# Early edge batches gathered from raw input rows and layer-normalised on chip, with the constant setup reordered around them

A Trainium2 kernel in raw Bass, reviewed for correctness before it was run.

## The reference

~~~python
import numpy as np
import jax
import jax.numpy as jnp
def _softmax(x, axis=-1):
    return jax.nn.softmax(x, axis=axis)
def _gelu(x):
    return jax.nn.gelu(x, approximate=True)
def _silu(x):
    return jax.nn.silu(x)
def _sigmoid(x):
    return jax.nn.sigmoid(x)
def _layernorm(x, axis=-1, eps=1e-05):
    m = jnp.mean(x, axis=axis, keepdims=True)
    v = jnp.var(x, axis=axis, keepdims=True)
    return (x - m) / jnp.sqrt(v + eps)
def _scatter_add(tgt, idx, src, axis=0):
    return tgt.at[idx].add(src)
def _segment_sum(src, seg, n):
    return jax.ops.segment_sum(src, seg, n)
kernel_name = 'mk_gps_d1_gnn_r8_3ffd64'
def setup_inputs(seed: int=0):
    np.random.seed(seed)
    _w = jnp.asarray
    def _rec_inputs():
        import jax
        import jax.numpy as jnp
        _gk = jax.random.key(seed)
        x = -0.0002117 + 1 * jax.random.normal(jax.random.fold_in(_gk, 1), (6250, 256), jnp.float32)
        _s = jax.random.randint(jax.random.fold_in(_gk, 2), (50000,), 0, 6250, jnp.int32)
        _d = jax.random.randint(jax.random.fold_in(_gk, 3), (50000,), 0, 6250, jnp.int32)
        _loop = jnp.arange(6250, dtype=jnp.int32)
        src = jnp.concatenate([_s, _d, _loop])
        dst = jnp.concatenate([_d, _s, _loop])
        _o = jnp.argsort(dst, stable=True)
        src = src[_o]
        dst = dst[_o]
        edge_weight = jax.random.uniform(jax.random.fold_in(_gk, 12), (106250,), jnp.float32, 0.0, 1)
        return (x, src, dst, edge_weight)
    x, src, dst, edge_weight = _rec_inputs()
    def _L0_gnn_setup():
        import jax, jax.numpy as jnp
        import numpy as np
        N_NODES = 12500
        N_EDGES = 200000
        D_IN = 256
        D_OUT = 256
        key = jax.random.key(seed)
        k1, k2, k3, k4, k5 = jax.random.split(key, 5)
        x = jax.random.normal(k1, (N_NODES, D_IN), dtype=jnp.float32)
        edge_src = jax.random.randint(k2, (N_EDGES,), 0, N_NODES, dtype=jnp.int32)
        edge_dst = jax.random.randint(k3, (N_EDGES,), 0, N_NODES, dtype=jnp.int32)
        edge_val = jax.random.uniform(k4, (N_EDGES,), dtype=jnp.float32)
        stdv = 1.0 / np.sqrt(D_OUT)
        weight = jax.random.uniform(k5, (D_IN, D_OUT), dtype=jnp.float32, minval=-stdv, maxval=stdv)
        return {'x': x, 'edge_src': edge_src, 'edge_dst': edge_dst, 'edge_val': edge_val, 'weight': weight}
    _L0_gnn_all = _L0_gnn_setup()
    _L0_gnn_in = {k: v for k, v in _L0_gnn_all.items() if k in ('weight',)}
    del _L0_gnn_all
    def _L0_mix_setup():
        import jax, jax.numpy as jnp
        import numpy as np
        HEADS = 8
        DIM_HEAD = 64
        EPS = 1e-05
        def _inst_norm_lastdim(t):
            mu = jnp.mean(t, axis=-1, keepdims=True)
            var = jnp.mean(jnp.square(t - mu), axis=-1, keepdims=True)
            return (t - mu) * jax.lax.rsqrt(var + EPS)
        key = jax.random.key(seed)
        k1, k2, k3, k4 = jax.random.split(key, 4)
        b, n, dim = (4, 1024, 256)
        inner = HEADS * DIM_HEAD
        x = jax.random.normal(k1, (b, n, dim), dtype=jnp.float32)
        Wqkv = jax.random.normal(k2, (3 * inner, dim), dtype=jnp.float32) * (1.0 / np.sqrt(dim))
        Wout = jax.random.normal(k3, (dim, inner), dtype=jnp.float32) * (1.0 / np.sqrt(inner))
        bout = jax.random.normal(k4, (dim,), dtype=jnp.float32) * 0.01
        return {'x': x, 'Wqkv': Wqkv, 'Wout': Wout, 'bout': bout}
    _L0_mix_all = _L0_mix_setup()
    _L0_mix_in = {k: v for k, v in _L0_mix_all.items() if k in ('Wqkv', 'Wout', 'bout')}
    del _L0_mix_all
    def _L0_ffn_setup():
        import jax, jax.numpy as jnp
        import numpy as np
        B, S, H, F, E, K = (8, 512, 256, 512, 16, 2)
        EPS = 1e-05
        key = jax.random.key(seed)
        ks = jax.random.split(key, 9)
        sc = 0.02
        return {'x': jax.random.normal(ks[0], (B, S, H), dtype=jnp.float32), 'gate_w': jax.random.normal(ks[1], (H, E), dtype=jnp.float32) * sc, 'gate_b': jnp.zeros((E,), dtype=jnp.float32), 'w1': jax.random.normal(ks[2], (E, H, F), dtype=jnp.float32) * sc, 'b1': jnp.zeros((E, F), dtype=jnp.float32), 'w2': jax.random.normal(ks[3], (E, F, H), dtype=jnp.float32) * sc, 'b2': jnp.zeros((E, H), dtype=jnp.float32), 'gamma': jnp.ones((H,), dtype=jnp.float32), 'beta': jnp.zeros((H,), dtype=jnp.float32)}
    _L0_ffn_all = _L0_ffn_setup()
    _L0_ffn_in = {k: v for k, v in _L0_ffn_all.items() if k in ('gate_w', 'gate_b', 'w1', 'b1', 'w2', 'b2', 'gamma', 'beta')}
    del _L0_ffn_all
    return {'x': x, 'src': src, 'dst': dst, 'edge_weight': edge_weight, 'L0_gnn_weight': _L0_gnn_in['weight'], 'L0_mix_Wqkv': _L0_mix_in['Wqkv'], 'L0_mix_Wout': _L0_mix_in['Wout'], 'L0_mix_bout': _L0_mix_in['bout'], 'L0_ffn_gate_w': _L0_ffn_in['gate_w'], 'L0_ffn_gate_b': _L0_ffn_in['gate_b'], 'L0_ffn_w1': _L0_ffn_in['w1'], 'L0_ffn_b1': _L0_ffn_in['b1'], 'L0_ffn_w2': _L0_ffn_in['w2'], 'L0_ffn_b2': _L0_ffn_in['b2'], 'L0_ffn_gamma': _L0_ffn_in['gamma'], 'L0_ffn_beta': _L0_ffn_in['beta']}
def reference(x, src, dst, edge_weight, L0_gnn_weight, L0_mix_Wqkv, L0_mix_Wout, L0_mix_bout, L0_ffn_gate_w, L0_ffn_gate_b, L0_ffn_w1, L0_ffn_b1, L0_ffn_w2, L0_ffn_b2, L0_ffn_gamma, L0_ffn_beta):
    import jax
    import jax.numpy as jnp
    def _L0_gnn_ref(x, edge_src, edge_dst, edge_val, weight):
        import jax, jax.numpy as jnp
        import numpy as np
        N_NODES = 12500
        N_EDGES = 200000
        D_IN = 256
        D_OUT = 256
        msgs = x[edge_src] * edge_val[:, None]
        agg = jax.ops.segment_sum(msgs, edge_dst, num_segments=x.shape[0])
        return agg @ weight
    def _L0_mix_ref(x, Wqkv, Wout, bout):
        import jax, jax.numpy as jnp
        import numpy as np
        HEADS = 8
        DIM_HEAD = 64
        EPS = 1e-05
        def _inst_norm_lastdim(t):
            mu = jnp.mean(t, axis=-1, keepdims=True)
            var = jnp.mean(jnp.square(t - mu), axis=-1, keepdims=True)
            return (t - mu) * jax.lax.rsqrt(var + EPS)
        b, n, dim = x.shape
        qkv = jnp.einsum('bnc,fc->bnf', x, Wqkv)
        q, k, v = jnp.split(qkv, 3, axis=-1)
        def to_heads(t):
            return t.reshape(b, n, HEADS, DIM_HEAD).transpose(0, 2, 1, 3)
        q, k, v = (to_heads(q), to_heads(k), to_heads(v))
        k = _inst_norm_lastdim(k)
        v = _inst_norm_lastdim(v)
        dots = jnp.einsum('bhnd,bhne->bhde', k, v)
        out = jnp.einsum('bhnd,bhde->bhne', q, dots) / n
        out = out.transpose(0, 2, 1, 3).reshape(b, n, HEADS * DIM_HEAD)
        return jnp.einsum('bnf,cf->bnc', out, Wout) + bout
    def _L0_ffn_ref(x, gate_w, gate_b, w1, b1, w2, b2, gamma, beta):
        import jax, jax.numpy as jnp
        import numpy as np
        B, S, H, F, E, K = (8, 512, 256, 512, 16, 2)
        EPS = 1e-05
        gate_logits = x @ gate_w + gate_b
        topk_vals, topk_idx = jax.lax.top_k(gate_logits, K)
        topk_w = jax.nn.softmax(topk_vals, axis=-1)
        h = jax.nn.relu(jnp.einsum('bsh,ehf->bsef', x, w1) + b1)
        expert_out = jnp.einsum('bsef,efh->bseh', h, w2) + b2
        sel = jnp.take_along_axis(expert_out, topk_idx[:, :, :, None], axis=2)
        moe = jnp.sum(topk_w[..., None] * sel, axis=2)
        y = x + moe
        mu = jnp.mean(y, axis=-1, keepdims=True)
        var = jnp.var(y, axis=-1, keepdims=True)
        return (y - mu) / jnp.sqrt(var + EPS) * gamma + beta
    xn = _layernorm(x, axis=-1)
    x = x + _L0_gnn_ref(xn, src, dst, edge_weight, L0_gnn_weight) + _L0_mix_ref(xn[None], L0_mix_Wqkv, L0_mix_Wout, L0_mix_bout)[0]
    x = x + _L0_ffn_ref(_layernorm(x, axis=-1)[None], L0_ffn_gate_w, L0_ffn_gate_b, L0_ffn_w1, L0_ffn_b1, L0_ffn_w2, L0_ffn_b2, L0_ffn_gamma, L0_ffn_beta)[0]
    return x
_drawn_inputs = setup_inputs
def setup_inputs(seed=0):
    import zlib
    import numpy as np
    out = dict(_drawn_inputs(seed))
    spreads = {'L0_ffn_gate_b': (0.0, 0.317),
     'L0_ffn_b1': (0.0, 0.8),
     'L0_ffn_b2': (0.0, 0.302),
     'L0_ffn_gamma': (1.0, 0.2),
     'L0_ffn_beta': (0.0, 0.1)}
    factors = {'L0_mix_bout': 8.0}
    for name, (base, spread) in spreads.items():
        noise = np.random.default_rng([zlib.crc32(name.encode()), seed]).standard_normal(out[name].shape)
        drawn = base * np.exp(spread * noise) if base else spread * noise
        out[name] = jnp.asarray(drawn.astype(out[name].dtype))
    for name, factor in factors.items():
        out[name] = (out[name] * factor).astype(out[name].dtype)
    return out
~~~

## The kernel before

This version passed the check below.

Parts that the change does not touch are left out, as marked.

~~~python
from contextlib import ExitStack
import concourse.bass as bass
from concourse import mybir
F32 = mybir.dt.float32
I32 = mybir.dt.int32
U32 = mybir.dt.uint32
ALU = mybir.AluOpType
ACT = mybir.ActivationFunctionType
AX = mybir.AxisListType
P = 128
N = 6250
D = 256
KD = D // P
CH = 7
NC = 7
NT = NC * CH
NP = NT * P
PADDED = NP - N
HEADS, DH = 8, 64
INNER = HEADS * DH
NJ = INNER // P
EPS = 1e-5
EDGES = 106250
GT = 3
WIN = 4
W = P // WIN
BT = GT * WIN
TILES = -(-EDGES // P)
NB = -(-TILES // BT)
NG = NB * WIN
ET = NB * BT
GW = 448
NW = NP // GW
ACT_ROWS = 5
E, F = 16, 512
FC = F // P
TS = 128
W1ROW = KD * F + FC
W2ROW = FC * D
W2BROW = W2ROW + D
PT = (0, 36, NT)
SUB = (0, 8, 16, 24, 30, 36, 42, 47, NT)
NPART, NSUB = len(PT) - 1, len(SUB) - 1
MOST = max(b - a for a, b in zip(SUB, SUB[1:]))
SUB_PART = [max(p for p in range(NPART) if PT[p] <= a) for a in SUB[:-1]]
PART = [max(p for p in range(NPART) if PT[p] <= q) for q in range(NT)]
ROWS_OF = [min(N, PT[p + 1] * P) - PT[p] * P for p in range(NPART)]
NTILES = [(2 * n + E * (TS - 1)) // TS for n in ROWS_OF]
XROWS = [(n + 4) * TS for n in NTILES]
MOSTLY, SURELY, MAYBE = 8, 4, 4
JOINED = ()
# ... lines 52 to 78 left out
RUNS, VISITS = runs()
VISITS_OF = [sum(n for s, _, n, _ in RUNS if s == t) for t in range(NSUB)]
LISTS = [sum(n > 0 for n in VISITS_OF[:s + 1]) for s in range(NSUB)]
FIRST_OF = [sum(VISITS_OF[:s]) for s in range(NSUB + 1)]
SURE_OF = [n - MAYBE - SURELY if ends_part(s) else n for s, n in [(s, sum(n for t, _, n, o in RUNS if t == s and not o)) for s in range(NSUB)]]
PART_END = [sum(n for s, _, n, _ in RUNS if SUB_PART[s] <= p) for p in range(NPART)]
WB = 3
XB = 4
DEALT = [n // WB * WB if s in [t for t in range(NSUB) if ends_part(t)] else 0
         for s, n in [(s, sum(n for t, _, n, o in RUNS if t == s and not o)) for s in range(NSUB)]]
MG = 2
GROUPS = [(a + i, min(a + i + MG, b)) for a, b in zip(SUB, SUB[1:]) for i in range(0, b - a, MG)]
FG = 2
EB, TB = 1, 6
FIN = [(a + i, min(a + i + FG, b)) for a, b in zip(PT, PT[1:]) for i in range(0, b - a, FG)]
FIN_OF = [[f for f in range(len(FIN)) if PART[FIN[f][0]] == p] for p in range(NPART)]
SLACK = 6
ZERO_TILES, ZERO_EVERY = 19, 4
# ... lines 97 to 100 left out
GATHER, SCATTER = 1.254, 1.28
EDGES_PE, KV_PE, MID_PE, MIX_PE, GATE_PE, TAKEN_PE, LEFT_PE = 2.4, 5.0, 11.0, 2.2, 1.0, 3.9, 0.5
RANK_PE, LAG, SPARE, LANDS = 0.7, 6.0, 4.0, 4.0
BEHIND, TOP_DVE, SLOTS_DVE, LINE_DVE = (13.0, 9.0), (8.0, 5.0), (11.0, 8.5), (7.0, 4.5)
EDGE_SPARE = 5.0
def plan():
# ... lines 107 to 210 left out
    while mixes or gates or routes or tiles or fins or waiting or closing:
# ... lines 212 to 222 left out
        elif waiting and waiting[0][1] <= now:
            closing.append(waiting[0][0])
            tail.append(("fin1", waiting.pop(0)[0]))
        hurried = last not in sent and (len(waiting) > 1 or any(r[0] == "slots" and now > r[2] - 6.0 for r in routes))
        while fins and len(waiting) < 4 and PART[FIN[fins[0]][0]] in over and not hurried:
            f = fins.pop(0)
            end.append(("pick", f))
# ... lines 230 to 236 left out
SLOTS, POOL_AFTER = plan()
ORDER = [w for s in SLOTS for w in s]
MIXES = [w[1] for w in ORDER if w[0] == "mix"]
GATES = [w[1] for w in ORDER if w[0] == "gate"]
FINS = [w[1] for w in ORDER if w[0] == "fin1"]
EARLY_FINS = sum(w[0] == "fin1" for b in range(NB) for w in SLOTS[b])
MIX_AT = {q: n for n, q in enumerate(q for g in MIXES for q in range(*GROUPS[g]))}
GATE_AT = {q: n for n, q in enumerate(q for g in GATES for q in range(*GROUPS[g]))}
_AT = {w[:2]: n for n, w in enumerate(ORDER)}
GATES_BEFORE = [sum(b - a for o, (a, b) in enumerate(GROUPS) if _AT["gate", o] < _AT["mix", g]) for g in range(len(GROUPS))]
MIXES_BEFORE = [sum(b - a for o, (a, b) in enumerate(GROUPS) if _AT["mix", o] < _AT["gate", g]) for g in range(len(GROUPS))]
FIN_AT = {q: n for n, q in enumerate(q for f in FINS for q in range(*FIN[f]))}
# ... lines 249 to 253 left out
TURNS = [("kv", q) for q in range(NT)]
# ... lines 255 to 259 left out
TURN_AT = {t: n for n, t in enumerate(TURNS)}
# ... lines 261 to 269 left out
def gps_layer(nc, x, src, dst, first_dst, edge_w, gnn_w, wkv, wq, wout, bout, gate_w, gate_b,
              w1b, w2b, gamma, beta, out):
    table = nc.dram_tensor("normed_rows", (NP, D), F32, kind="Internal").ap()
    xs = [nc.dram_tensor(f"rows_by_slot{i}", (XROWS[i], D), F32, kind="Internal").ap() for i in range(NPART)]
    ys = [nc.dram_tensor(f"results_by_slot{i}", (XROWS[i], D), F32, kind="Internal").ap() for i in range(NPART)]
    with ExitStack() as ctx:
        def sb(name, shape, dt=F32):
            return ctx.enter_context(nc.sbuf_tensor(name, shape, dt))
        def sem(name):
            return ctx.enter_context(nc.semaphore(name))
# ... lines 280 to 284 left out
        S = [sb(f"S{i}", [P, BT, W]) for i in range(2)]
# ... lines 286 to 289 left out
        M = sb("M", [P, KD, D])
        KV_ROOM = KD * 2 * INNER + 2 * NJ * D + NJ * P + 3 * 2 * INNER
        MOE_ROOM = WB * (W1ROW + W2BROW) + 2 * (FC * TS + KD * TS) + XB * D
# ... lines 293 to 319 left out
        R = E * MOST
# ... lines 321 to 325 left out
        dstrel = sb("dstrel", [P, ET])
        ew = sb("ew", [P, ET])
        src_sb = sb("src_sb", [P, ET], I32)
        relp = sb("relp", [P, NB])
        base_i = sb("base_i", [P, NB], I32)
        ident = sb("ident", [P, P])
        iota = sb("iota", [P, P])
        ones = sb("ones", [P, P])
        upper = sb("upper", [P, P])
        gate_sb = sb("gate_sb", [P, KD, 96])
        bout_b = sb("bout_b", [P, D])
        gamma_b = sb("gamma_b", [P, D])
        beta_b = sb("beta_b", [P, D])
        gb_b = sb("gb_b", [P, E])
        logits = sb("logits", [P, MG, E])
        top8 = sb("top8", [P, MG, 8])
        top8_i = sb("top8_i", [P, MG, 8], U32)
        top = sb("top", [P, 2, NT])
        bn = sb("bn", [P, CH, 6])
        mv = sb("mv", [P, NT, 2])
        rstd = sb("rstd", [P, NT])
        std0 = sb("std0", [P, NT])
        nmr = sb("nmr", [P, NT])
        f_bn = sb("f_bn", [P, FG, 6])
        f_mv = sb("f_mv", [P, FG, 2])
        f_r = sb("f_r", [P, FG])
        kv_var = [sb(f"kv_var{i}", [P, 2 * HEADS]) for i in range(2)]
        kv_r = sb("kv_r", [P, 2 * HEADS])
        kv_s = sb("kv_s", [P, HEADS])
        eps_t = sb("eps_t", [P, 1])
        slot_f = sb("slot_f", [P, 2, NT])
        prob = sb("prob", [P, 2, NT])
# ... lines 358 to 394 left out
        ps = ctx.enter_context(nc.psum_tensor("ps", [P, 8, 512], F32))
# ... lines 396 to 407 left out
        consts_in = sem("consts_in")
        pool_consts = sem("pool_consts")
        dve_consts = sem("dve_consts")
        tables_in = sem("tables_in")
# ... lines 412 to 420 left out
        bad_counted = sem("bad_counted")
        flag_ready = sem("flag_ready")
        gen_idx_in = sem("gen_idx_in")
        gen_gathered = sems("gen_gathered", GT)
        gen_selected = sem("gen_selected")
        gen_done = sem("gen_done")
        gen_added = sem("gen_added")
        pool_past = sem("pool_past")
        gathered = sems("gathered", 2)
        compared = sem("compared")
        selected = sem("selected")
        batch_done = sem("batch_done")
        acc_copied = sem("acc_copied")
        pm_ready = sem("pm_ready")
        placed_done = sem("placed_done")
        agg_added = sem("agg_added")
        turned = sem("turned")
        turn_copied = sem("turn_copied")
        kv_done = sem("kv_done")
# ... lines 440 to 491 left out
        f_out = sems("f_out", EB + TB)
        def after(eng, s, n):
            if n > 0:
                eng.wait_ge(s, n)
# ... lines 496 to 523 left out
        def run(eng, stages, slot, between=None):
            for n, stage in enumerate(SLOTS[slot]):
# ... lines 526 to 530 left out
                elif stage[2] == 0:
                    s, g0, n, _ = RUNS[stage[1]]
                    eng.wait_ge(listed, LISTS[s])
                    expert = eng.value_load(etab[0:1, g0:g0 + 1], min_val=0, max_val=E)
                    with eng.If(expert < E):
                        for j in range(n):
                            stages["moe"](stage[1], j)
                    with eng.Else():
                        stages["left_out"](stage[1])
            if len(SLOTS[slot]) < 2 and between:
                between(slot)
        TABLES = [(dstrel[:, :].bitcast(I32), dst), (first_i, first_dst.to_broadcast([P, NG]))]
        CONSTS = [(ew[:, :], edge_w), (src_sb[:, :], src), (wkv_sb, wkv)]
        LATER = [(wq_sb, wq), (wout_sb, wout), (gnn_sb[:, :, :], gnn_w), (gate_sb[:, :, :], gate_w),
                 (bout_b[:, :], bout.to_broadcast([P, D])), (gamma_b[:, :], gamma.to_broadcast([P, D])),
                 (beta_b[:, :], beta.to_broadcast([P, D])), (gb_b[:, :], gate_b.to_broadcast([P, E]))]
        ZEROED = []
        for p in range(NPART):
            piece, surely = ZERO_TILES * TS, -(-2 * ROWS_OF[p] // TS) * TS
            ZEROED += [(xs[p][r:min(r + piece, XROWS[p]), :], min(r + piece, XROWS[p]) - r) for r in range(0, XROWS[p], piece)]
            ZEROED.append((ys[p][surely:, :], XROWS[p] - surely))
        assert ZERO_EVERY * len(ZEROED) <= NT
        def rows_of(t, q, n=1):
            return t[q * P:(q + n) * P, :].rearrange("(j p) d -> p j d", p=P)
        POOL_CONSTS = 11 + 2 * len(dealt)
        block = ctx.enter_context(nc.Block())
        @block.sync
        def _(sp):
            sp.dma_start(X2[:, 0:2, :], rows_of(x, 0, 2)).then_inc(x_in[0], 16)
            sp.dma_start(X2[:, 2:CH, :], rows_of(x, 2, CH - 2)).then_inc(x_in[NC], 16)
            for o, i in TABLES:
                sp.dma_start(o, i).then_inc(tables_in, 16)
            for c in range(1, NC):
                sp.dma_start(X2[:, c * CH:(c + 1) * CH, :], rows_of(x, c * CH, CH)).then_inc(x_in[c], 16)
            for o, i in CONSTS:
                sp.dma_start(o, i).then_inc(consts_in, 16)
            for c in range(NC):
                sp.wait_ge(normed, ACT_ROWS * (c + 1))
                sp.wait_ge(dve_normed, c + 1)
                sp.dma_start(rows_of(table, c * CH, CH), X2[:, c * CH:(c + 1) * CH, :]).then_inc(table_out, 16)
            for o, i in LATER:
                sp.dma_start(o, i).then_inc(later_in, 16)
# ... lines 573 to 575 left out
            with sp.If(bad > 0):
                with sp.Fori(0, NG) as g:
                    sp.wait_ge(gen_done, g * NW + 1)
                    sp.dma_start(idx_gen[:, :], src[:, bass.ds(g * GT, GT)]).then_inc(gen_idx_in, 16)
            def load_rows(r, j):
                s, g0, n, _ = RUNS[r]
                if j < n:
                    g, p = g0 + j, SUB_PART[s]
                    t = sp.value_load(ttab[0:1, g:g + 1], min_val=0, max_val=NTILES[p] + 1)
                    after(sp, xg_turned, g - XB + 1)
                    sp.dma_start(xg[g % XB], xs_tiles[p][bass.ds(t, 1)].rearrange("a p d -> (a p) d")).then_inc(xg_in[g % XB], 16)
            def load_weights(r, j):
                _, g0, n, _ = RUNS[r]
# ... lines 589 to 593 left out
                with sp.If(new > 0):
                    e = sp.value_load(etab[0:1, g:g + 1], min_val=0, max_val=E - 1)
                    after(sp, relu_done, g - WB + 1)
                    sp.dma_start(w1_sb[s], w1b[bass.ds(e, 1)].rearrange("a p w -> (a p) w")).then_inc(w1_in[s], 16)
                    after(sp, y_done, g - WB + 1)
                    sp.dma_start(w2_sb[s], w2b[bass.ds(e, 1)].rearrange("a p w -> (a p) w")).then_inc(w2_in[s], 16)
                with sp.Else():
                    skip(sp, w1_in[s], g // WB, 1, 16)
# ... lines 602 to 637 left out
                run(sp, {"moe": moe, "left_out": left_out, "fin2": fin2}, b)
            for f in late:
                store(f)
            for i in range(EB + TB):
                sp.wait_ge(f_out[i], 16 * sum(FIN[f][1] - FIN[f][0] for f in FINS if fin_buffer(f) == i))
        @block.gpsimd
        def _(pool):
            pool.memset(ones[:], 1.0).then_inc(pool_consts, 1)
            pool.memset(eps_t[:], EPS).then_inc(pool_consts, 1)
            pool.memset(aggT[:, :, :], 0.0).then_inc(pool_consts, 1)
            pool.memset(bd, 0.0).then_inc(pool_consts, 1)
            pool.memset(zeros, 0.0).then_inc(pool_consts, 1)
            pool.iota(iota[:], [[1, P]], base=0, channel_multiplier=0, allow_small_or_imprecise_dtypes=True).then_inc(pool_consts, 1)
            pool.iota(iota_gen, [[1, GW]], base=0, channel_multiplier=0, allow_small_or_imprecise_dtypes=True).then_inc(pool_consts, 1)
            pool.wait_ge(pool_consts, 1)
            pool.affine_select(out=ident[:], in_=ones[:], compare_op=ALU.is_equal, fill=0.0, base=0,
                               pattern=[[-1, P]], channel_multiplier=1).then_inc(pool_consts, 1)
            pool.affine_select(out=upper[:], in_=ones[:], compare_op=ALU.is_gt, fill=0.0, base=0,
                               pattern=[[1, P]], channel_multiplier=-1).then_inc(pool_consts, 1)
            pool.iota(small[:, 128:129], [[0, 1]], base=0, channel_multiplier=1,
                      allow_small_or_imprecise_dtypes=True).then_inc(pool_consts, 1)
            ends = [b for b in range(1, NB) if begun(b) != begun(b - 1)] + [NB]
            for b0, b1 in zip([0] + ends, ends):
                low = pool.memset(lowest[:, b0:b1], float(begun(b0) * P))
            low.then_inc(pool_consts, 1)
            for s, t in dealt.items():
                m = DEALT[s]
                pool.iota(t[:, 0:m].rearrange("p (a b) -> p a b", b=WB), [[1, m // WB], [m // WB, WB]], base=0, channel_multiplier=0,
                          allow_small_or_imprecise_dtypes=True).then_inc(pool_consts, 1)
                pool.iota(t[:, m:], [[1, VISITS_OF[s] - m]], base=m, channel_multiplier=0,
                          allow_small_or_imprecise_dtypes=True).then_inc(pool_consts, 1)
            pool.wait_ge(table_out, 16 * NC)
            pool.wait_ge(flag_ready, 1)
            bad = pool.value_load(flag[0:1, 0:1], min_val=0, max_val=P)
            with pool.If(bad > 0):
                with pool.Fori(0, NG) as g:
                    pool.wait_ge(gen_idx_in, 16 * (g + 1))
                    pool.sem_inc(pool_past)
                    for t in range(GT):
                        pool.indirect_dma_start(
                            out=ring[:, t, :], out_offset=None, in_=table,
                            in_offset=bass.IndirectOffsetOnAxis(ap=idx_gen[:, t:t + 1], axis=0),
                        ).then_inc(gen_gathered[t], 16)
                pool.wait_ge(gen_done, NG * NW + 1)
            def scatter(s):
# ... lines 683 to 685 left out
                if s == 0:
                    pool.wait_ge(zero_out, 16 * len(ZEROED))
                for q in range(SUB[s], SUB[s + 1]):
                    for k in range(2):
                        pool.indirect_dma_start(
                            out=xs[p], out_offset=bass.IndirectOffsetOnAxis(ap=slot_i[:, k, q:q + 1], axis=0),
                            in_=X2[:, q, :], in_offset=None).then_inc(scattered[s], 16)
            def pick(f):
                p, i = PART[FIN[f][0]], fin_buffer(f)
                for s in range(2):
                    pool.wait_ge(ys_out[s], 16 * visits_with(s, PART_END[p]))
                after(pool, f_out[i], 16 * fin_before(f))
                if i >= EB:
                    pool.wait_ge(batch_done, NB)
                for n, q in enumerate(range(*FIN[f])):
                    for k in range(2):
                        pool.indirect_dma_start(
                            out=pk[i][k][:, n, :], out_offset=None, in_=ys[p],
                            in_offset=bass.IndirectOffsetOnAxis(ap=slot_i[:, k, q:q + 1], axis=0),
                        ).then_inc(picked[i], 16)
            pool.wait_ge(consts_in, 16 * len(CONSTS))
            for b in range(NB):
                after(pool, batch_done, b - 1)
                for m in range(min(BT, TILES - b * BT)):
                    pool.indirect_dma_start(
                        out=ring[:, b % 2 * BT + m, :], out_offset=None, in_=table,
                        in_offset=bass.IndirectOffsetOnAxis(ap=src_sb[:, b * BT + m:b * BT + m + 1], axis=0),
                    ).then_inc(gathered[b % 2], 16)
                for stage in POOL_AFTER[b]:
                    {"scatter": scatter, "pick": pick}[stage[0]](stage[1])
            for stage in POOL_AFTER[NB]:
                {"scatter": scatter, "pick": pick}[stage[0]](stage[1])
        @block.scalar
        def _(act):
            act.wait_ge(pool_consts, 2)
            for c in range(NC):
                act.wait_ge(stats_done, c + 1)
                act.activation(std0[:, c * CH:(c + 1) * CH], mv[:, c * CH:(c + 1) * CH, 1], ACT.Sqrt,
                               bias=eps_t[:]).then_inc(std_done, 1)
                act.wait_ge(rstd_done, c + 1)
                for q in range(c * CH, c * CH + ACT_ROWS):
                    act.activation(X2[:, q, :], X2[:, q, :], ACT.Identity, bias=nmr[:, q:q + 1],
                                   scale=rstd[:, q:q + 1]).then_inc(normed, 1)
            act.wait_ge(pool_consts, POOL_CONSTS)
            def copy_turned(kind, q):
                n = TURN_AT[kind, q]
                act.wait_ge(turned, n + 1)
                after_turn_used(act, n)
                act.copy(tT[n % 2][:, :], tps).then_inc(turn_copied, 1)
            def zero_rows(t, rows):
                act.dma_start(t.rearrange("(p a) d -> p a d", p=P),
                              zeros.unsqueeze(1).to_broadcast([P, rows // P, D])).then_inc(zero_out, 16)
            def root(q):
                act.wait_ge(kv_var_done, q + 1)
                act.activation(kv_var[q % 2][:, :], kv_var[q % 2][:, :], ACT.Sqrt, bias=eps_t[:],
                               scale=1.0 / DH).then_inc(kv_std_done, 1)
            def kv(q):
                if q == 0:
# ... lines 744 to 764 left out
            def gate(g):
                a, b = GROUPS[g]
                act.wait_ge(y_stats, g + 1)
                act.activation(rstd[:, a:b], mv[:, a:b, 1], ACT.Sqrt, bias=eps_t[:]).then_inc(y_std, 1)
                act.wait_ge(y_rstd, g + 1)
                def row(q):
                    act.wait_ge(w_done, GATE_AT[q] + 1)
                    act.activation(X2[:, q, :], X2[:, q, :], ACT.Identity, bias=nmr[:, q:q + 1],
                                   scale=rstd[:, q:q + 1]).then_inc(y_normed, 1)
                row(a)
                for q in range(a, b):
# ... lines 776 to 790 left out
            def store_y(r, j):
                g, p = RUNS[r][1] + j, SUB_PART[RUNS[r][0]]
                t = act.value_load(ttab[0:1, g:g + 1], min_val=0, max_val=NTILES[p] + 1)
                act.wait_ge(y_done, g + 1)
                act.dma_start(ys_tiles[p][bass.ds(t, 1)].rearrange("a p d -> (a p) d"), yo[g % 2]).then_inc(ys_out[g % 2], 16)
            def moe(r, j):
                s, g0, n, _ = RUNS[r]
# ... lines 798 to 821 left out
            def fin2(f):
                n = FIN[f][1] - FIN[f][0]
                act.wait_ge(f_stats, FINS.index(f) + 1)
                act.activation(f_r[:, 0:n], f_mv[:, 0:n, 1], ACT.Sqrt, bias=eps_t[:]).then_inc(f_std, 1)
            for b in range(NB + 1):
                if b < NB:
                    act.wait_ge(batch_done, b + 1)
                    after(act, placed_done, b)
                    act.copy(accs[:, :], acc).then_inc(acc_copied, 1)
# ... lines 831 to 833 left out
        def _(dve):
            def stats_chunk(c):
# ... lines 836 to 842 left out
                for j in range(CH):
                    dve.bn_aggr(mv[:, c * CH + j, :], bn[:, j, :])
                dve.drain().then_inc(stats_done, 1)
            def scale_chunk(c):
                cols = slice(c * CH, (c + 1) * CH)
                dve.wait_ge(std_done, c + 1)
                dve.reciprocal(rstd[:, cols], std0[:, cols])
                dve.drain()
                dve.scalar_tensor_tensor(out=nmr[:, cols], in0=mv[:, cols, 0], scalar=-1.0, in1=rstd[:, cols],
                                         op0=ALU.mult, op1=ALU.mult)
                dve.drain().then_inc(rstd_done, 1)
                for q in range(c * CH + ACT_ROWS, (c + 1) * CH):
                    ins = dve.tensor_scalar(X2[:, q, :], X2[:, q, :], rstd[:, q:q + 1], nmr[:, q:q + 1],
                                            ALU.mult, ALU.add)
                ins.then_inc(dve_normed, 1)
            stats_chunk(0)
            for c in range(1, NC):
                stats_chunk(c)
                scale_chunk(c - 1)
            scale_chunk(NC - 1)
            dve.wait_ge(tables_in, 16 * len(TABLES))
            dve.wait_ge(pool_consts, POOL_CONSTS)
            dve.tensor_copy(base_w, first_i)
            dve.tensor_copy(dstrel[:, :], dstrel[:, :].bitcast(I32))
            dve.drain()
            w3 = base_w.rearrange("p (b w) -> p b w", w=WIN)
            dve.tensor_tensor(w3, w3, lowest.unsqueeze(2).to_broadcast([P, NB, WIN]), ALU.max)
            dve.drain()
            dve.tensor_scalar(base_b, w3[:, :, 0], float(NP - P), None, ALU.min)
            d3 = dstrel[:, :].rearrange("p (g t) -> p g t", t=GT)
            dve.tensor_tensor(d3, d3, base_w.unsqueeze(2).to_broadcast([P, NG, GT]), ALU.subtract)
# ... lines 874 to 877 left out
            dve.tensor_reduce(small[:, 0:1], dstrel[:, :], AX.X, ALU.max)
            dve.tensor_reduce(small[:, 1:2], dstrel[:, :], AX.X, ALU.min)
            dve.drain()
            for w in range(WIN):
                part = slice(w * W, (w + 1) * W)
                dve.tensor_scalar(relp[part, :], a3[part, :, w], small[part, 128:129], float(-w * W), ALU.add, ALU.add)
            dve.tensor_reduce(small[:, 3:4], ahead_w, AX.X, ALU.min)
            dve.tensor_tensor(sq[:, 0:ET].rearrange("p (g t) -> p g t", t=GT), d3,
                              ahead_w.unsqueeze(2).to_broadcast([P, NG, GT]), ALU.add)
            dve.drain()
            dve.tensor_reduce(small[:, 2:3], sq[:, 0:ET], AX.X, ALU.max)
            dve.tensor_tensor(small[:, 1:2], small[:, 1:2], small[:, 3:4], ALU.min)
            dve.drain()
            dve.tensor_scalar(small[:, 4:5], small[:, 0:1], float(W), None, ALU.is_ge)
            dve.tensor_scalar(small[:, 5:6], small[:, 1:2], 0.0, None, ALU.is_lt)
            dve.tensor_scalar(small[:, 6:7], small[:, 2:3], float(P), None, ALU.is_ge)
            dve.drain()
            dve.tensor_tensor(small[:, 4:5], small[:, 4:5], small[:, 5:6], ALU.max)
            dve.drain()
            dve.tensor_tensor(small[:, 4:5], small[:, 4:5], small[:, 6:7], ALU.max).then_inc(bad_found, 1)
            dve.wait_ge(bad_counted, 1)
            dve.tensor_copy(flag[:, :], ps[0:1, 3, 0:1]).then_inc(flag_ready, 1)
            dve.tensor_scalar(small[:, 7:8], ps[:, 3, 0:1], 0.0, None, ALU.is_equal)
            dve.wait_ge(consts_in, 16 * len(CONSTS))
            k3 = wkv_sb.rearrange("p k (h d) -> p (k h) d", d=DH)
            m3 = sq[:, 0:KD * 2 * HEADS]
            dve.tensor_reduce(m3, k3, AX.X, ALU.add)
            dve.drain()
            dve.tensor_scalar(m3, m3, 1.0 / DH, None, ALU.mult)
            dve.drain()
            dve.tensor_tensor(k3, k3, m3.unsqueeze(2).to_broadcast([P, KD * 2 * HEADS, DH]), ALU.subtract)
            dve.drain().then_inc(dve_consts, 1)
            dve.wait_ge(flag_ready, 1)
            bad = dve.value_load(flag[0:1, 0:1], min_val=0, max_val=P)
            dve.sem_inc(gen_added, 1)
            with dve.If(bad > 0):
                with dve.Fori(0, NG) as g:
                    dve.tensor_tensor(dst_gen[:, :], dstrel[:, bass.ds(g * GT, GT)],
                                      base_w[:, bass.ds(g, 1)].to_broadcast([P, GT]), ALU.add)
                    dve.drain()
                    with dve.Fori(0, NW) as v:
                        dve.wait_ge(gen_done, g * NW + v + 1)
                        for t in range(GT):
                            dve.tensor_scalar(Sgen[:, t, :], iota_gen, dst_gen[:, t:t + 1],
                                              ew[:, bass.ds(g * GT + t, 1)], ALU.is_equal, ALU.mult)
                        dve.drain().then_inc(gen_selected, 1)
                        dve.tensor_scalar(dst_gen[:, :], dst_gen[:, :], float(-GW), None, ALU.add)
                        dve.wait_ge(gen_done, g * NW + v + 2)
                        win = aggT[:, :, bass.ds(v * GW, GW)]
                        dve.tensor_tensor(win, win, ps[:, 4:4 + KD, 0:GW], ALU.add)
                        dve.drain().then_inc(gen_added, 1)
            dve.tensor_scalar(ew[:, :], ew[:, :], small[:, 7:8], None, ALU.mult)
            dve.drain()
            def select(b):
                cols = slice(b * BT, (b + 1) * BT)
                after(dve, batch_done, b - 1)
                dve.tensor_tensor(S[b % 2][:, :, :], iota[:, 0:W].unsqueeze(1).to_broadcast([P, BT, W]),
                                  dstrel[:, cols].unsqueeze(2).to_broadcast([P, BT, W]), ALU.is_equal).then_inc(compared, 1)
                after(dve, placed_done, b - 1)
                dve.tensor_scalar(Pm[b % 2][:, :], iota[:, :], relp[:, b:b + 1], None, ALU.is_equal).then_inc(pm_ready, 1)
                dve.wait_ge(compared, b + 1)
                dve.tensor_tensor(S[b % 2][:, :, :], S[b % 2][:, :, :],
                                  ew[:, cols].unsqueeze(2).to_broadcast([P, BT, W]), ALU.mult).then_inc(selected, 1)
            def add(b):
                start = dve.value_load(base_i[0:1, b:b + 1], min_val=0, max_val=NP - P)
# ... lines 943 to 946 left out
            def scale_k(q):
                dve.wait_ge(kv_std_done, q + 1)
                dve.reciprocal(kv_r[:, :], kv_var[q % 2][:, :]).then_inc(kv_r_done, 1)
                dve.wait_ge(kv_r_done, q + 1)
                dve.tensor_tensor(kv_s[:, :], kv_r[:, 0:HEADS], kv_r[:, HEADS:], ALU.mult).then_inc(kv_s_done, 1)
# ... lines 952 to 962 left out
            def mid(_):
                scale_k(NT - 1)
                dve.wait_ge(dots_done, NT)
                for a in range(2):
                    half = slice(a * DH, (a + 1) * DH)
                    dve.tensor_scalar(bd[half, :, half], dotps[half, :, half], 1.0 / N, None, ALU.mult).then_inc(bd_done, 1)
                dve.wait_ge(later_in, 16 * len(LATER))
            def mix(g):
                a, b = GROUPS[g]
# ... lines 972 to 975 left out
                def stats(q):
                    dve.wait_ge(x2_done, MIX_AT[q] + 1)
                    dve.bn_stats(bn[:, q - a, :], X2[:, q, :]).then_inc(y_bn, 1)
                def last(q):
                    dve.tensor_tensor(last_add[q], X2[:, q, :].rearrange("p (k n) -> p k n", k=KD),
# ... lines 981 to 998 left out
            def gate(g):
                a, b = GROUPS[g]
                dve.wait_ge(y_std, g + 1)
                dve.reciprocal(rstd[:, a:b], rstd[:, a:b]).then_inc(y_recip, 1)
                dve.wait_ge(y_recip, g + 1)
                dve.scalar_tensor_tensor(out=nmr[:, a:b], in0=mv[:, a:b, 0], scalar=-1.0, in1=rstd[:, a:b],
# ... lines 1005 to 1024 left out
            def rank(s):
                nt, cols, (h1, h2, hs, _, _, _, _) = views(s)
                dve.tensor_tensor(prob[:, 1, cols], top[:, 1, cols], top[:, 0, cols], ALU.subtract).then_inc(exp_in, 1)
                if s == 0:
                    dve.wait_ge(zero_out, 16 * len(ZEROED))
                for k, h in enumerate((h1, h2)):
                    dve.tensor_tensor(h.rearrange("p (e i) -> p e i", e=E), iota[:, 0:E].unsqueeze(2).to_broadcast([P, E, nt]),
# ... lines 1032 to 1229 left out
            def fin1(f):
# ... lines 1231 to 1242 left out
                for n in range(b - a):
                    dve.wait_ge(f_summed, n0 + n + 1)
                    dve.bn_stats(f_bn[:, n, :], zt[i][:, n, :]).then_inc(f_bn_done, 1)
                for n in range(b - a):
                    dve.wait_ge(f_bn_done, n0 + n + 1)
                    agg = dve.bn_aggr(f_mv[:, n, :], f_bn[:, n, :])
                agg.then_inc(f_stats, 1)
            def fin2(f):
# ... lines 1251 to 1257 left out
                dve.wait_ge(f_std, FINS.index(f) + 1)
                dve.reciprocal(f_r[:, 0:b - a], f_r[:, 0:b - a]).then_inc(f_recip, 1)
                dve.wait_ge(f_recip, FINS.index(f) + 1)
                for n in range(b - a):
# ... lines 1262 to 1268 left out
                if b + 1 < NB:
                    select(b + 1)
                run(dve, {"kv": kv, "mid": mid, "mix": mix, "gate": gate, "rank": rank, "slots": slots, "line": line_up, "list": list_visits,
                          "moe": moe, "left_out": left_out, "fin1": fin1, "fin2": fin2}, b, add if b < NB else None)
        @block.tensor
        def _(pe):
            def edges(b):
                pe.wait_ge(selected, b + 1)
                pe.wait_ge(gathered[b % 2], 16 * sum(min(BT, TILES - o * BT) for o in range(b % 2, b + 1, 2)))
                after(pe, agg_added, b)
                for t in range(GT):
                    for w in range(WIN):
                        m = w * GT + t
                        mm = pe.matmul(acc[w * W:(w + 1) * W, :], S[b % 2][:, m, :], ring[:, b % 2 * BT + m, :],
                                       start=(t == 0), stop=(t == GT - 1), skip_group_check=True,
                                       tile_position=(0, w * W))
                mm.then_inc(batch_done, 1)
            def place(b):
                pe.wait_ge(acc_copied, b + 1)
                pe.wait_ge(pm_ready, b + 1)
                for k in range(KD):
                    mm = pe.matmul(placed[:, k * P:(k + 1) * P], accs[:, k * P:(k + 1) * P], Pm[b % 2][:, :],
                                   start=True, stop=True, skip_group_check=True)
                mm.then_inc(placed_done, 1)
            def turn(kind, q, rows):
                n = TURN_AT[kind, q]
                after(pe, turn_copied, n)
                for k in range(KD):
                    mm = pe.transpose(tps[:, k * P:(k + 1) * P], rows[:, k * P:(k + 1) * P], ident[:])
                mm.then_inc(turned, 1)
            def kv_mm(q):
# ... lines 1300 to 1323 left out
            def mid(_):
                dots(NT - 2)
                dots(NT - 1)
                pe.wait_ge(later_in, 16 * len(LATER))
                pe.wait_ge(bd_done, 2)
                for a in range(NJ):
# ... lines 1330 to 1421 left out
                if j:
                    layer2(r, j - 1)
                if j + 1 == n:
                    layer2(r, j)
            def left_out(r):
                _, g0, n, _ = RUNS[r]
                skip(pe, xg_turned, g0, n)
                skip(pe, l1_done, g0, n)
                skip(pe, l2_done, g0, n)
            pe.wait_ge(pool_consts, POOL_CONSTS)
            pe.wait_ge(bad_found, 1)
            pe.matmul(ps[:, 3, 0:1], ones[:], small[:, 4:5], start=True, stop=True).then_inc(bad_counted, 1)
            pe.wait_ge(dve_consts, 1)
            pe.wait_ge(normed, ACT_ROWS * NC)
            pe.wait_ge(dve_normed, NC)
            pe.wait_ge(flag_ready, 1)
            bad = pe.value_load(flag[0:1, 0:1], min_val=0, max_val=P)
            pe.sem_inc(gen_done, 1)
            with pe.If(bad > 0):
                with pe.Fori(0, NG) as g:
                    with pe.Fori(0, NW) as v:
# ... lines 1443 to 1446 left out
                        for t in range(GT):
                            for f in range(KD):
                                mm = pe.matmul(ps[:, 4 + f, 0:GW], ring[:, t, f * P:(f + 1) * P], Sgen[:, t, :],
                                               start=(t == 0), stop=(t == GT - 1), skip_group_check=True)
                        mm.then_inc(gen_done, 1)
                pe.wait_ge(gen_added, NG * NW + 1)
# ... lines 1453 to 1457 left out
def kernel(x, src, dst, edge_weight, L0_gnn_weight, L0_mix_Wqkv, L0_mix_Wout, L0_mix_bout,
# ... lines 1459 to 1493 left out
    for name, a in arrays.items():
        a = np.ascontiguousarray(a)
        feed[f"in_{name}"] = a
        args[name] = nc.dram_tensor(f"in_{name}", a.shape, mybir.dt.from_np(a.dtype), kind="ExternalInput").ap()
    args["out"] = nc.dram_tensor("result", (NP, D), F32, kind="ExternalOutput").ap()
# ... lines 1499 to 1502 left out
~~~

## The change

The aggregation could not start until every normalised row had been written to the DRAM table and the window check had finished. This version gathers the first `RAW = 2` edge batches straight from `x` as soon as the source indices arrive. It then normalises those rows in place in `ring`: VectorE computes the statistics and ScalarE applies the scale and bias. The indices get their own early load and semaphore, the memsets that are not needed at once move behind the first gather, and the iota of the rarely used general path moves into that path.

~~~diff
--- before.py
+++ after.py
@@ -31,8 +31,9 @@
 ET = NB * BT
 GW = 448
 NW = NP // GW
 ACT_ROWS = 5
+RAW = 2
 E, F = 16, 512
 FC = F // P
 TS = 128
 W1ROW = KD * F + FC
@@ -341,8 +342,12 @@
         top8 = sb("top8", [P, MG, 8])
         top8_i = sb("top8_i", [P, MG, 8], U32)
         top = sb("top", [P, 2, NT])
         bn = sb("bn", [P, CH, 6])
+        raw_bn = sb("raw_bn", [P, BT, 6])
+        raw_mv = sb("raw_mv", [P, RAW * BT, 2])
+        raw_r = sb("raw_r", [P, RAW * BT])
+        raw_n = sb("raw_n", [P, RAW * BT])
         mv = sb("mv", [P, NT, 2])
         rstd = sb("rstd", [P, NT])
         std0 = sb("std0", [P, NT])
         nmr = sb("nmr", [P, NT])
@@ -426,8 +431,14 @@
         gen_done = sem("gen_done")
         gen_added = sem("gen_added")
         pool_past = sem("pool_past")
         gathered = sems("gathered", 2)
+        src_in = sem("src_in")
+        gen_iota = sem("gen_iota")
+        raw_stats = sem("raw_stats")
+        raw_std = sem("raw_std")
+        raw_scale = sem("raw_scale")
+        raw_normed = sem("raw_normed")
         compared = sem("compared")
         selected = sem("selected")
         batch_done = sem("batch_done")
         acc_copied = sem("acc_copied")
@@ -539,9 +550,9 @@
                         stages["left_out"](stage[1])
             if len(SLOTS[slot]) < 2 and between:
                 between(slot)
         TABLES = [(dstrel[:, :].bitcast(I32), dst), (first_i, first_dst.to_broadcast([P, NG]))]
-        CONSTS = [(ew[:, :], edge_w), (src_sb[:, :], src), (wkv_sb, wkv)]
+        CONSTS = [(ew[:, :], edge_w), (wkv_sb, wkv)]
         LATER = [(wq_sb, wq), (wout_sb, wout), (gnn_sb[:, :, :], gnn_w), (gate_sb[:, :, :], gate_w),
                  (bout_b[:, :], bout.to_broadcast([P, D])), (gamma_b[:, :], gamma.to_broadcast([P, D])),
                  (beta_b[:, :], beta.to_broadcast([P, D])), (gb_b[:, :], gate_b.to_broadcast([P, E]))]
         ZEROED = []
@@ -551,14 +562,14 @@
             ZEROED.append((ys[p][surely:, :], XROWS[p] - surely))
         assert ZERO_EVERY * len(ZEROED) <= NT
         def rows_of(t, q, n=1):
             return t[q * P:(q + n) * P, :].rearrange("(j p) d -> p j d", p=P)
-        POOL_CONSTS = 11 + 2 * len(dealt)
         block = ctx.enter_context(nc.Block())
         @block.sync
         def _(sp):
             sp.dma_start(X2[:, 0:2, :], rows_of(x, 0, 2)).then_inc(x_in[0], 16)
             sp.dma_start(X2[:, 2:CH, :], rows_of(x, 2, CH - 2)).then_inc(x_in[NC], 16)
+            sp.dma_start(src_sb[:, :], src).then_inc(src_in, 16)
             for o, i in TABLES:
                 sp.dma_start(o, i).then_inc(tables_in, 16)
             for c in range(1, NC):
                 sp.dma_start(X2[:, c * CH:(c + 1) * CH, :], rows_of(x, c * CH, CH)).then_inc(x_in[c], 16)
@@ -643,13 +654,9 @@
         @block.gpsimd
         def _(pool):
             pool.memset(ones[:], 1.0).then_inc(pool_consts, 1)
             pool.memset(eps_t[:], EPS).then_inc(pool_consts, 1)
-            pool.memset(aggT[:, :, :], 0.0).then_inc(pool_consts, 1)
-            pool.memset(bd, 0.0).then_inc(pool_consts, 1)
-            pool.memset(zeros, 0.0).then_inc(pool_consts, 1)
             pool.iota(iota[:], [[1, P]], base=0, channel_multiplier=0, allow_small_or_imprecise_dtypes=True).then_inc(pool_consts, 1)
-            pool.iota(iota_gen, [[1, GW]], base=0, channel_multiplier=0, allow_small_or_imprecise_dtypes=True).then_inc(pool_consts, 1)
             pool.wait_ge(pool_consts, 1)
             pool.affine_select(out=ident[:], in_=ones[:], compare_op=ALU.is_equal, fill=0.0, base=0,
                                pattern=[[-1, P]], channel_multiplier=1).then_inc(pool_consts, 1)
             pool.affine_select(out=upper[:], in_=ones[:], compare_op=ALU.is_gt, fill=0.0, base=0,
@@ -665,12 +672,28 @@
                 pool.iota(t[:, 0:m].rearrange("p (a b) -> p a b", b=WB), [[1, m // WB], [m // WB, WB]], base=0, channel_multiplier=0,
                           allow_small_or_imprecise_dtypes=True).then_inc(pool_consts, 1)
                 pool.iota(t[:, m:], [[1, VISITS_OF[s] - m]], base=m, channel_multiplier=0,
                           allow_small_or_imprecise_dtypes=True).then_inc(pool_consts, 1)
+            pool.wait_ge(src_in, 16)
+            def gather(b, rows):
+                after(pool, batch_done, b - 1)
+                for m in range(min(BT, TILES - b * BT)):
+                    pool.indirect_dma_start(
+                        out=ring[:, b % 2 * BT + m, :], out_offset=None, in_=rows,
+                        in_offset=bass.IndirectOffsetOnAxis(ap=src_sb[:, b * BT + m:b * BT + m + 1], axis=0),
+                    ).then_inc(gathered[b % 2], 16)
+            gather(0, x)
+            pool.memset(aggT[:, :, :], 0.0).then_inc(pool_consts, 1)
+            pool.memset(bd, 0.0).then_inc(pool_consts, 1)
+            pool.memset(zeros, 0.0).then_inc(pool_consts, 1)
+            for b in range(1, RAW):
+                gather(b, x)
             pool.wait_ge(table_out, 16 * NC)
             pool.wait_ge(flag_ready, 1)
             bad = pool.value_load(flag[0:1, 0:1], min_val=0, max_val=P)
             with pool.If(bad > 0):
+                pool.wait_ge(raw_normed, RAW * BT)
+                pool.iota(iota_gen, [[1, GW]], base=0, channel_multiplier=0, allow_small_or_imprecise_dtypes=True).then_inc(gen_iota, 1)
                 with pool.Fori(0, NG) as g:
                     pool.wait_ge(gen_idx_in, 16 * (g + 1))
                     pool.sem_inc(pool_past)
                     for t in range(GT):
@@ -702,16 +725,11 @@
                         pool.indirect_dma_start(
                             out=pk[i][k][:, n, :], out_offset=None, in_=ys[p],
                             in_offset=bass.IndirectOffsetOnAxis(ap=slot_i[:, k, q:q + 1], axis=0),
                         ).then_inc(picked[i], 16)
-            pool.wait_ge(consts_in, 16 * len(CONSTS))
             for b in range(NB):
-                after(pool, batch_done, b - 1)
-                for m in range(min(BT, TILES - b * BT)):
-                    pool.indirect_dma_start(
-                        out=ring[:, b % 2 * BT + m, :], out_offset=None, in_=table,
-                        in_offset=bass.IndirectOffsetOnAxis(ap=src_sb[:, b * BT + m:b * BT + m + 1], axis=0),
-                    ).then_inc(gathered[b % 2], 16)
+                if b >= RAW:
+                    gather(b, table)
                 for stage in POOL_AFTER[b]:
                     {"scatter": scatter, "pick": pick}[stage[0]](stage[1])
             for stage in POOL_AFTER[NB]:
                 {"scatter": scatter, "pick": pick}[stage[0]](stage[1])
@@ -725,9 +743,17 @@
                 act.wait_ge(rstd_done, c + 1)
                 for q in range(c * CH, c * CH + ACT_ROWS):
                     act.activation(X2[:, q, :], X2[:, q, :], ACT.Identity, bias=nmr[:, q:q + 1],
                                    scale=rstd[:, q:q + 1]).then_inc(normed, 1)
-            act.wait_ge(pool_consts, POOL_CONSTS)
+            for b in range(RAW):
+                mine = slice(b * BT, (b + 1) * BT)
+                act.wait_ge(raw_stats, b + 1)
+                act.activation(raw_r[:, mine], raw_mv[:, mine, 1], ACT.Sqrt, bias=eps_t[:]).then_inc(raw_std, 1)
+                act.wait_ge(raw_scale, b + 1)
+                for m in range(b * BT, (b + 1) * BT):
+                    act.activation(ring[:, m, :], ring[:, m, :], ACT.Identity, bias=raw_n[:, m:m + 1],
+                                   scale=raw_r[:, m:m + 1]).then_inc(raw_normed, 1)
+            act.wait_ge(pool_consts, 10 + 2 * len(dealt))
             def copy_turned(kind, q):
                 n = TURN_AT[kind, q]
                 act.wait_ge(turned, n + 1)
                 after_turn_used(act, n)
@@ -859,10 +885,26 @@
             for c in range(1, NC):
                 stats_chunk(c)
                 scale_chunk(c - 1)
             scale_chunk(NC - 1)
+            def raw_rows(b):
+                mine = slice(b * BT, (b + 1) * BT)
+                dve.wait_ge(gathered[b % 2], 16 * BT)
+                for m in range(BT):
+                    dve.bn_stats(raw_bn[:, m, :], ring[:, b * BT + m, :])
+                dve.drain()
+                for m in range(BT):
+                    dve.bn_aggr(raw_mv[:, b * BT + m, :], raw_bn[:, m, :])
+                dve.drain().then_inc(raw_stats, 1)
+                dve.wait_ge(raw_std, b + 1)
+                dve.reciprocal(raw_r[:, mine], raw_r[:, mine])
+                dve.drain()
+                dve.scalar_tensor_tensor(out=raw_n[:, mine], in0=raw_mv[:, mine, 0], scalar=-1.0, in1=raw_r[:, mine],
+                                         op0=ALU.mult, op1=ALU.mult)
+                dve.drain().then_inc(raw_scale, 1)
+            raw_rows(0)
             dve.wait_ge(tables_in, 16 * len(TABLES))
-            dve.wait_ge(pool_consts, POOL_CONSTS)
+            dve.wait_ge(pool_consts, 7 + 2 * len(dealt))
             dve.tensor_copy(base_w, first_i)
             dve.tensor_copy(dstrel[:, :], dstrel[:, :].bitcast(I32))
             dve.drain()
             w3 = base_w.rearrange("p (b w) -> p b w", w=WIN)
@@ -897,8 +939,10 @@
             dve.tensor_tensor(small[:, 4:5], small[:, 4:5], small[:, 6:7], ALU.max).then_inc(bad_found, 1)
             dve.wait_ge(bad_counted, 1)
             dve.tensor_copy(flag[:, :], ps[0:1, 3, 0:1]).then_inc(flag_ready, 1)
             dve.tensor_scalar(small[:, 7:8], ps[:, 3, 0:1], 0.0, None, ALU.is_equal)
+            for b in range(1, RAW):
+                raw_rows(b)
             dve.wait_ge(consts_in, 16 * len(CONSTS))
             k3 = wkv_sb.rearrange("p k (h d) -> p (k h) d", d=DH)
             m3 = sq[:, 0:KD * 2 * HEADS]
             dve.tensor_reduce(m3, k3, AX.X, ALU.add)
@@ -910,8 +954,9 @@
             dve.wait_ge(flag_ready, 1)
             bad = dve.value_load(flag[0:1, 0:1], min_val=0, max_val=P)
             dve.sem_inc(gen_added, 1)
             with dve.If(bad > 0):
+                dve.wait_ge(gen_iota, 1)
                 with dve.Fori(0, NG) as g:
                     dve.tensor_tensor(dst_gen[:, :], dstrel[:, bass.ds(g * GT, GT)],
                                       base_w[:, bass.ds(g, 1)].to_broadcast([P, GT]), ALU.add)
                     dve.drain()
@@ -1274,8 +1319,10 @@
         def _(pe):
             def edges(b):
                 pe.wait_ge(selected, b + 1)
                 pe.wait_ge(gathered[b % 2], 16 * sum(min(BT, TILES - o * BT) for o in range(b % 2, b + 1, 2)))
+                if b < RAW:
+                    pe.wait_ge(raw_normed, (b + 1) * BT)
                 after(pe, agg_added, b)
                 for t in range(GT):
                     for w in range(WIN):
                         m = w * GT + t
@@ -1427,9 +1474,9 @@
                 _, g0, n, _ = RUNS[r]
                 skip(pe, xg_turned, g0, n)
                 skip(pe, l1_done, g0, n)
                 skip(pe, l2_done, g0, n)
-            pe.wait_ge(pool_consts, POOL_CONSTS)
+            pe.wait_ge(pool_consts, 10 + 2 * len(dealt))
             pe.wait_ge(bad_found, 1)
             pe.matmul(ps[:, 3, 0:1], ones[:], small[:, 4:5], start=True, stop=True).then_inc(bad_counted, 1)
             pe.wait_ge(dve_consts, 1)
             pe.wait_ge(normed, ACT_ROWS * NC)
~~~

## The check

The check is the build for the chip, then a run in the instruction-level simulator with its race detector on. The run must end, and the outputs must be finite and agree with the reference within bounds. The ways it can end:

A. it passes
B. a data race: two accesses to the same memory (SBUF, PSUM or DRAM) that nothing orders, a PSUM bank conflict among them
C. a semaphore race: a wait that different increments can meet, or an increment or clear that is not ordered with a wait and can change what the wait sees
D. deadlock or hang: instructions wait on each other for ever, whether the build finds the cycle, the simulator stops, or the run times out
E. NaN or inf turns up in an output or on the way
F. wrong values: finite, but they differ from the reference by more than the check allows
G. a read of memory that was never written or still holds another tile's data, or an access out of bounds
H. the build refuses the kernel: no space, an operand or instruction that the hardware rules do not allow, or a check of the builder such as low-precision accumulation
I. the chip stops the program with an error

## The review, before the run

**`ring`, halves 0 and 1.** Pool's `gather(0, x)` and `gather(1, x)` write slots 0–23.
- VectorE reads each half after `dve.wait_ge(gathered[b % 2], 16 * BT)`, which is 192. Twelve DMAs of 16 each give exactly 192, so every one must have landed.
- ScalarE overwrites the rows only after `raw_scale`, which follows `raw_stats`, so the statistics reads are finished.
- PE waits for `raw_normed >= (b + 1) * BT`, that is 12 and then 24. ScalarE increments once per row, in order.
- Reuse is guarded. `gather(2, table)` waits for `batch_done >= 1` and `gather(3, table)` for 2. Both lie behind the matmuls that read the halves and behind the VectorE waits, so later increments of `gathered` cannot satisfy the early waits.

**`pool_consts`.**
- The early increments are ones, eps, iota, ident, upper, the `small` iota and `low`. That is 7, plus two per `dealt` entry.
- aggT, bd and zeros bring it to 10 plus the same. The literals in the VectorE, ScalarE and PE waits match.
- VectorE no longer waits for the aggT and bd memsets directly. PE does, before the matmul that raises `bad_counted`. VectorE waits on that before `mid` writes `bd` or any add touches `aggT`.
- ScalarE reads `zeros` only after its own wait for 10 plus two per `dealt` entry.

**`src_sb` and `consts_in`.** Pool waits `src_in >= 16` before its first indexed read. `CONSTS` now holds two entries and its visible consumers use `len(CONSTS)`.

**Deadlock.**
- Pool reaches both raw gathers without needing VectorE, ScalarE or PE.
- `raw_rows(0)` needs ScalarE's square root, which comes after the chunk rows that VectorE has already released.
- `raw_rows(1)` comes after `flag_ready`. Pool gets the flag without it.
- ScalarE sits at `raw_stats >= 2` meanwhile, and nothing in the flag computation needs ScalarE.

**Small tiles.**
- `raw_bn` is reused for batch 1 after the drain that follows batch 0's `bn_aggr`.
- `raw_mv`, `raw_r` and `raw_n` use separate columns per batch.
- Drains separate statistics, aggregation, reciprocal and the product. The in-place reciprocal is bracketed by `raw_std` and `raw_scale`.

**Values.**
- The table is written and `x` is loaded through the same `rows_of`, so a source index means the same row in both.
- The formula (256 columns, sqrt(var + eps), reciprocal, identity with scale and bias) is the one used for the table.
- Batches 0 and 1 are full: TILES is 831 and NB is 70.

**General path (`bad > 0`).**
- It overwrites `ring` slots that hold raw batches, and `gather` is not called for those batches again.
- `ew` is multiplied by `small[:, 7:8]`, which is 0 then, so finite stale rows contribute nothing.
- Pool waits for all 24 `raw_normed` before writing `iota_gen` or gathering. VectorE waits for `gen_iota`.
- `idx_gen` is loaded by SP without a `raw_normed` wait. That matters only if it overlaps `ring`, and only if this branch runs.

**Space.** The new tiles take 72 + 48 + 24 + 24 = 168 floats, or 672 bytes per partition. The layout is dense. The SBUF page of the Trainium skill gives about 208 KiB usable per partition, and the visible sizes appear to leave room. Six more semaphores should fit.

**Least trusted place.** `ring` is now written much earlier than before, when only work after `flag_ready` wrote it. `first_i`, `base_w`, `lowest` and `ahead_w` look like views of shared memory whose definitions are not shown. If `first_i` sat in `ring`, the gather would race with the table load. The special care given to `iota_gen`, with no change to the others, suggests that they live elsewhere.

Chances: A 0.76, B 0.09, C 0.02, D 0.03, E 0.01, F 0.03, G 0.01, H 0.04, I 0.01.

Forecast: A

## The result

The version passed the check. It also gave the right result on a Trainium2 chip.

## Why

The change moves the first 24 edge tiles off the normed table. They are gathered from `x` into `ring` and normalised in place, so four engines now touch those rows in turn. The version passed the check, and every hand-over that can be read has a wait.

**Gather to statistics.** `dve.wait_ge(gathered[b % 2], 16 * BT)` waits for 192. Twelve DMAs of 16 make exactly 192, and `gathered` has one semaphore per half, so the value cannot be reached while a gather into that half is in flight. Batches 0 and 1 are full: 831 tiles against 24. The second batch of a half cannot add to the count early. `gather(2, table)` waits for `batch_done >= 1`, which follows `edges(0)`, which follows `raw_normed` and so this very wait.

**Statistics to scaling.** ScalarE writes `raw_r` after `raw_stats`. VectorE inverts it in place after `raw_std` and drains before forming `raw_n`. ScalarE reads both after `raw_scale`. `raw_bn` is shared by the two batches, but a drain follows the `bn_aggr` that reads it. The other three tiles have separate columns per batch.

**Scaling to matmul.** `pe.wait_ge(raw_normed, (b + 1) * BT)` asks for 12, then 24, and ScalarE adds one per row in order. The `gathered` wait alone says nothing of ScalarE's rewriting of those rows.

**Constants.** Pool's first seven increments are ones, eps, iota, ident, upper, the `small` iota and `low`; `dealt` adds two each. That gives VectorE's `7 + 2 * len(dealt)`. The three later memsets make 10, which ScalarE and PE wait for. VectorE is covered for aggT and bd through PE: PE's wait for 10 plus the `dealt` terms stands before the matmul that raises `bad_counted`, and VectorE waits on that before `mid`. Keeping the old sum of 11 would have hung the waiters, because the `iota_gen` increment moved to `gen_iota`.

**Progress.** Pool issues both raw gathers and the memsets before it waits for `flag_ready`. On VectorE, `raw_rows(0)` stands after the last `scale_chunk`. On ScalarE, the matching square root stands after its chunk loop, so neither waits for something behind itself. `raw_rows(1)` stands after VectorE raises `flag_ready`, and the flag needs nothing from ScalarE's second trip. A gather from `table` in place of `x` at the early point would not have been ordered after the stores that raise `table_out`.

**Values.** `gather(b, x)` uses the row index that indexes `table`, and `rows_of` maps both alike. The formula is the same: variance plus EPS, root, reciprocal, then scale and bias.

**Not settled.** Nothing printed shows whether `bad > 0` was taken, so the general path counts as not run. There `raw_normed >= RAW * BT` guards Pool's writes, and `gen_iota` guards VectorE's read. Where `ring`, `iota_gen`, `idx_gen` and `first_i` lie is in omitted lines. For the path that ran, the clean race detector speaks against an overlap that would conflict with the early gathers. No timing is shown, so the gain in speed is not established.

## On a chip

A simulator pass leaves open the real overlap on silicon: the Trainium skill's page "VectorE: DVE Perf Modes" reports stale same-engine reads on trn2 when nothing stands between writer and reader. The new code puts `dve.drain()` or a semaphore at each such place, and this version also gave the right result on a Trainium2 chip. Nothing shown says whether that run took the `bad > 0` path.

## The review in hindsight

The forecast was right. The deciding steps were counting `gathered` to 192 with the reuse guard behind `batch_done`, and recounting `pool_consts` as 7 and 10 plus the `dealt` terms. Tracing bd and aggT through PE and `bad_counted` closed the visible dependencies that VectorE no longer waits for directly.

One sentence is stated more firmly than the printed code allows: `ring` was earlier touched when "only work after `flag_ready` wrote it". The old gathers do stand after that flag. The old iota into `iota_gen` stood well before it, however, and the new wait on `raw_normed` before that iota hints that it may share space with `ring`. The same paragraph uses that hint, so the two claims do not sit well together. The forecast did not depend on it.

## What to carry to other kernels

When setup work is reordered behind a counting semaphore, recount the increments in program order for each waiter. For every producer that a lowered threshold no longer covers, find the other chain that still orders it. When rows begin to be rewritten in place after a load, the final reader needs a wait or an explicit drain that covers the rewrite, not the load alone, and the buffer's reuse must stand behind that reader. A DMA wait should equal the full sum of the increments issued on its semaphore up to the last DMA it needs, and no later DMA on that semaphore should be able to start before those increments have landed, since the DMA page of the Trainium skill says a partial count does not tell which bytes have landed.
